# A change to a kernel

A Trainium2 kernel in raw Bass. Each change is traced through the code before it is run; then its result is given, and at the end why.

## The inputs

From the reference program:

~~~python
kernel_name = 'mk_xattn_seq_d1_seqx_r4_64a91f'
~~~

The reference program's inputs, by name, type and shape:

~~~text
x: float32 [16, 112, 320]
ctx_2048: float32 [16, 375, 512]
fside_S_0: float32 [112]
L0_xattn_W_q: float32 [320, 320]
L0_xattn_W_k: float32 [512, 320]
L0_xattn_W_v: float32 [512, 320]
L0_xattn_W_k_ip: float32 [512, 320]
L0_xattn_W_v_ip: float32 [512, 320]
L0_xattn_W_out: float32 [320, 320]
L0_xattn_b_out: float32 [320]
~~~

## The kernel

This version passes the check below. Parts that the changes do not touch are left out, as marked.

~~~python
import concourse.bass as bass
from concourse import mybir
from concourse.alu_op_type import AluOpType as ALU
from contextlib import ExitStack
F32 = mybir.dt.float32
F16 = mybir.dt.float16
ACT = mybir.ActivationFunctionType
AX = mybir.AxisListType
B, S, C = 16, 112, 320
T, E = 375, 512
NIP = 4
TX = T - NIP
H = 20
DH = C // H
P = 128
EC = E // P
CC = (C + P - 1) // P
# ... lines 18 to 20 left out
TROWS = [min(TC, TX - i * TC) for i in range(NT)]
VW = DH + 1 + NIP
NB = 18
HX = H - NB
XR = P - S
XP = S // XR
NBX = HX * XP
GROUPS = ((0, 6), (6, 12), (12, NBX), (NBX, NB))
BW = 2 * 2 * VW
META = 1 + NIP
EPS = 1e-12
SEM_SCALE = 0.5
W_UP = 64.0
# ... lines 34 to 42 stand in the diff
WHOLE = (PIECE_Q, PIECES_K[-1], PIECE_TURN_G)
MAKE_STEP, TAKE_STEP = {}, {}
for piece in range(NM):
# ... lines 46 to 48 left out
NX = EC + 1
PIECES_TEXT, PIECE_X = tuple(range(EC)), EC
# ... lines 51 to 64 left out
SOFT_LATER = 1
SOFT = len(SOFT_AT)
SOFT_NORMS, SOFT_ARGS = 4, 10
# ... lines 68 to 76 stand in the diff
    return next(n for n, (t0, t1) in enumerate(GROUPS) if t0 <= t < t1)
def column(t):
    return (t - GROUPS[group(t)][0]) * BW
def place(a, k):
    return START_ORDER.index(k) if a.n == 0 else k
def channels(j):
    return P if j < CC - 1 else CR
class Batch:
    def __init__(self, n, odd, pair):
        self.n, self.odd, self.pair = n, odd, pair
    def next(self):
        return Batch(self.n + 1, 1 - self.odd, self.pair + self.odd)
# ... lines 89 to 96 stand in the diff
        def sb(name, shape, dt=F32):
            return stack.enter_context(nc.sbuf_tensor(name, shape, dt))
        def ps(name, shape):
            return stack.enter_context(nc.psum_tensor(name, shape, F32))
        def sem(name):
            return stack.enter_context(nc.semaphore(name))
        ident = sb("ident", [P, P])
        ident_16 = sb("ident_16", [P, P], F16)
# ... lines 105 to 107 left out
        wq_sb = sb("wq_sb", [P, CC, CC * P])
        wo_sb = sb("wo_sb", [P, CC, C])
        wq_hi = sb("wq_hi", [P, CC, CC * P], F16)
        wq_lo = sb("wq_lo", [P, CC, CC * P], F16)
        wo_hi = sb("wo_hi", [P, CC, C], F16)
        wo_lo = sb("wo_lo", [P, CC, C], F16)
        w_raw = sb("w_raw", [P, EC, 4, C])
        w_hi = sb("w_hi", [P, EC, 2, C], F16)
        w_lo = sb("w_lo", [P, EC, 2, C], F16)
        wk_last = sb("wk_last", [P, EC, 2, CR], F16)
        ip_rows = sb("ip_rows", [B * NIP, E])
# ... lines 119 to 124 left out
        kip_hi = sb("kip_hi", [P, CC, NIP, B], F16)
        kip_lo = sb("kip_lo", [P, CC, NIP, B], F16)
        vip_rows = sb("vip_rows", [B * NIP, C])
        vip_diag = sb("vip_diag", [H * NIP, B, C])
        ctx_sb = sb("ctx_sb", [P, EC, T])
        x_sb = [sb(f"x_sb{i}", [S, C]) for i in range(2)]
        xt_sb = [sb(f"xt_sb{i}", [P, CC, S]) for i in range(2)]
        x_bias = [sb(f"x_bias{i}", [S, C]) for i in range(2)]
        text_hi = [sb(f"text_hi{i}", [P, EC, T_PAD], F16) for i in range(2)]
# ... lines 134 to 145 stand in the diff
        gram_2hi = sb("gram_2hi", [TC, 2, TX], F16)
        val = [sb(f"val{i}", [TC, NT, H, 2 * VW], F16) for i in range(2)]
        low = sb("low", [P, 4])
        prob = sb("prob", [P, 4, T])
        pT_hi = sb("pT_hi", [TC, 2, NT, S_PAD], F16)
        pT_lo = sb("pT_lo", [TC, 2, NT, S_PAD], F16)
        prob_16 = sb("prob_16", [P, 2, TX], F16)
        dual = sb("dual", [P, 2, TX])
        quad_junk = sb("quad_junk", [P, TX])
        raw = sb("raw", [P, H, BW])
        meta = [sb(f"meta{i}", [P, H, META]) for i in range(2)]
# ... lines 157 to 169 left out
        ps_score = [ps(f"ps_score{i}", [P, 512]) for i in range(2)]
# ... lines 171 to 174 left out
        s_w = [sem(f"s_w{i}") for i in range(4)]
        s_wq, s_wo, s_ip = sem("s_wq"), sem("s_wo"), sem("s_ip")
        s_small = sem("s_small")
        s_ctx, s_x = sem("s_ctx"), [sem(f"s_x{i}") for i in range(2)]
        s_xt = [sem(f"s_xt{i}") for i in range(2)]
        s_ctx0 = [sem(f"s_ctx0_{e}") for e in range(EC)]
        s_vip_out, s_vip_in = sem("s_vip_out"), sem("s_vip_in")
# ... lines 182 to 189 stand in the diff
        s_prep, s_prep_hi, s_prep_lo, s_part_lo = sem("s_prep"), sem("s_prep_hi"), sem("s_prep_lo"), sem("s_part_lo")
        s_split_hi, s_split_lo, s_split_pool = sem("s_split_hi"), sem("s_split_lo"), sem("s_split_pool")
        s_xbias, s_kip = sem("s_xbias"), sem("s_kip")
        s_score, s_low, s_prob = sem("s_score"), sem("s_low"), sem("s_prob")
        s_ip_score = sem("s_ip_score")
        s_pT, s_pT_hi, s_pT_lo = sem("s_pT"), sem("s_pT_hi"), sem("s_pT_lo")
        s_prob_16, s_dual = sem("s_prob_16"), sem("s_dual")
        s_gram, s_val, s_quad, s_half = sem("s_gram"), sem("s_val"), sem("s_quad"), sem("s_half")
        s_early = sem("s_early")
        s_vals, s_chain, s_soft, s_rn = sem("s_vals"), sem("s_chain"), sem("s_soft"), sem("s_rn")
        s_fin_exp, s_attn_hi = sem("s_fin_exp"), sem("s_attn_hi")
        s_text_out, s_fin, s_fin_ev = sem("s_text_out"), sem("s_fin"), sem("s_fin_ev")
        SETUP_BANKS = (ps_prep[0], ps_gram[0], ps_gram[1])
# ... lines 203 to 210 left out
        def load_rows(eng, dst, src, s):
            eng.dma_start(dst[:, 0:CC - 1, 0:C], src[0:(CC - 1) * P, :].rearrange("(c p) n -> p c n", p=P)).then_inc(s, 16)
            eng.dma_start(dst[0:CR, CC - 1, 0:C], src[(CC - 1) * P:C, :]).then_inc(s, 16)
        def load_context_weight(eng, i):
            eng.dma_start(w_raw[:, :, i, :], (w_k, w_v, w_k_ip, w_v_ip)[i].rearrange("(c p) n -> p c n", p=P)).then_inc(s_w[i], 16)
        def q_to_dram(eng, a, hl):
            eng.dma_start(q_bounce[a.odd, hl].rearrange("(c p) s -> p c s", p=P), (q_hi, q_lo)[hl][:, :, :]).then_inc(s_q_out[hl], 16)
        def k_to_dram(eng, a, hl):
            eng.dma_start(k_bounce[a.odd, hl].rearrange("(c p) t -> p c t", p=P), (k_hi, k_lo)[hl][:, :, :]).then_inc(s_k_out[hl], 16)
        def stack_q(eng, a, term):
            src, dst, p0 = q_bounce[a.odd, term // 2], q_st[a.odd], 32 * term
            eng.dma_start(dst[p0:p0 + DH, :, 0:S], src[0:NB * DH].rearrange("(t p) s -> p t s", p=DH)).then_inc(s_qst[a.odd], 16)
            for e in range(HX):
                eng.dma_start(dst[p0 + DH:p0 + 2 * DH, e * XP:(e + 1) * XP, S:P],
                              src[(NB + e) * DH:(NB + e + 1) * DH].rearrange("p (j c) -> p j c", c=XR)).then_inc(s_qst[a.odd], 16)
        def stack_k(eng, a, term):
            src, dst, p0 = k_bounce[a.odd, term % 2], k_st[a.odd], 32 * term
# ... lines 228 to 236 stand in the diff
                sp.wait_ge(s_split_hi, NX * (a.n - 1) + PIECES_TEXT[-1] + 1)
                sp.wait_ge(s_split_lo, len(DVE_PIECES) * a.n)
                sp.wait_ge(s_split_pool, len(POOL_PIECES) * a.n - 1)
                sp.dma_start(ctx_sb[:, :, :], ctx_t[a.n, :, :].rearrange("(c p) t -> p c t", p=P)).then_inc(s_ctx, 16)
            def load_xt(a):
                reached(sp, s_split_hi, NX * (a.n - 1))
                reached(sp, s_split_pool, len(POOL_PIECES) * (a.n - 1))
                sp.dma_start(xt_sb[a.odd][:, 0:CC - 1, :], x_t[a.n, 0:(CC - 1) * P, :].rearrange("(c p) s -> p c s", p=P)).then_inc(s_xt[a.odd], 16)
                sp.dma_start(xt_sb[a.odd][0:CR, CC - 1, :], x_t[a.n, (CC - 1) * P:C, :]).then_inc(s_xt[a.odd], 16)
# ... lines 246 to 248 left out
            def bounce_q(a):
                if a.n >= 2:
                    sp.wait_ge(s_qst[a.odd], STACKED * a.pair)
                sp.wait_ge(s_prep_hi, NM * a.n + place(a, PIECE_Q) + 1)
                q_to_dram(sp, a, 0)
                sp.wait_ge(s_prep_lo, NM * a.n + place(a, PIECE_Q) + 1)
                q_to_dram(sp, a, 1)
# ... lines 256 to 265 stand in the diff
                sp.wait_ge(s_stack, 1)
                sp.wait_ge(s_q_out[term // 2], 16 * (a.n + 1))
                stack_q(sp, a, term)
            def bring_k(a, term):
                reached(sp, s_score, NB * (a.n - 1))
# ... lines 271 to 313 stand in the diff
                for t in range(NB):
                    if turning and t == 0:
# ... lines 316 to 334 stand in the diff
        def _(pool):
            for x_ in xt_sb:
                nc.gpsimd.memset(x_[:, CC - 1, :], 0.0)
            nc.gpsimd.memset(wq_sb[:, 0:CC - 1, C:CC * P], 0.0)
            for w_ in (wq_sb, wo_sb):
# ... lines 340 to 343 left out
            nc.gpsimd.affine_select(out=ident[:, :], in_=ident[:, :], compare_op=ALU.not_equal, fill=1.0,
                                    base=0, pattern=[[-1, P]], channel_multiplier=1).then_inc(s_const, 1)
            for t_ in (*text_hi, *text_lo):
# ... lines 347 to 352 stand in the diff
                nc.gpsimd.memset(t_[:, CC - 1, :, :], 0.0)
            nc.gpsimd.memset(ident_16[:, :], 0.0).then_inc(s_fill, 1)
# ... lines 355 to 362 stand in the diff
            nc.gpsimd.memset(attn[:, C:CC * P], 0.0)
            nc.gpsimd.memset(prob[:, :, TX:T], 0.0)
# ... lines 365 to 370 stand in the diff
                reached(pool, s_fin_ev, NF * (a.n - 1))
                nc.gpsimd.tensor_tensor(x_bias[a.odd][:, :], x_sb[a.odd][:, :], bias_sb[:, :], ALU.add).then_inc(s_xbias, 1)
            def batch_k_ip(a):
                reached(pool, s_kst[1 - a.odd], STACKED * (a.last().pair + 1))
# ... lines 375 to 399 stand in the diff
                reached(pool, s_quad, g - 1)
                nc.gpsimd.tensor_tensor(dual[0:r, t % 2, :], prob[0:r, g % 4, 0:TX], prob_16[0:r, t % 2, :], ALU.subtract).then_inc(s_dual, 1)
            def sum_values(h0, h1):
                return nc.gpsimd.tensor_tensor(vals[:, h0:h1, :], raw[0:S, h0:h1, 0:VW], raw[0:S, h0:h1, VW:2 * VW], ALU.add)
            def inverse_roots(h0, h1):
                nc.gpsimd.tensor_tensor(nrm[:, 3, h0:h1], nrm[:, 2, h0:h1], minus_half[0:S, h0:h1], ALU.pow).then_inc(s_rn, 1)
# ... lines 406 to 414 left out
            def end(f, step):
                if step == VALS_STEP:
                    pool.wait_ge(s_half, len(GROUPS) * (f.n + 1))
                    pool.wait_ge(s_moved, MOVED * (f.n + 1))
                    sum_values(EARLY, H).then_inc(s_vals, 1)
# ... lines 420 to 422 left out
                if step == TEXT_OUT_STEP:
                    pool.wait_ge(s_vals, f.n + 1)
                    reached(pool, s_fin_ev, NF * f.n)
                    nc.gpsimd.tensor_tensor(text_out[:, :].rearrange("s (h d) -> s h d", d=DH), vals[:, :, 0:DH],
                                            rsum[:, :].unsqueeze(2).to_broadcast([S, H, DH]), ALU.mult).then_inc(s_text_out, 1)
# ... lines 428 to 450 left out
        def _(pe):
            def split3(dst, parts_l, parts_r, chunks, part=None):
                n, total = 0, 3 * chunks
                for c in range(chunks):
                    for a, b_ in ((0, 0), (0, 1), (1, 0)):
                        if part is None or c in part:
# ... lines 457 to 459 left out
            w = (w_hi, w_lo)
            def make(a, k, banks=ps_prep, half0=0, half1=2, at=0):
                bank = banks[place(a, k) % len(banks)]
                text = (text_hi[a.odd], text_lo[a.odd])
                part = range(half0 * EC // 2, half1 * EC // 2)
# ... lines 465 to 473 stand in the diff
                if k in PIECES_K:
                    j = k - PIECES_K[0]
                    m = channels(j)
                    if j < CC - 1:
                        last = split3(bank[:, 0:TX], lambda h_, e: w[h_][:, e, 0, j * P:(j + 1) * P],
                                      lambda h_, e: text[h_][:, e, 0:TX], EC, part)
                    else:
                        if isinstance(a.n, int) and a.n == 0:
                            pe.wait_ge(s_wk_last, 2)
# ... lines 483 to 491 left out
                elif k in PIECES_G:
                    i = PIECES_G.index(k)
                    m, n0 = TROWS[i], i * TC
                    hi, lo = text
# ... lines 496 to 509 left out
                else:
                    i = PIECES_V.index(k)
                    m, n0 = TROWS[i], i * TC
                    last = split3(bank[:, 0:C], lambda h_, e: text[h_][:, e, n0:n0 + P],
                                  lambda h_, e: w[h_][:, e, 1, :], EC, part)
                if half1 == 2:
                    last.then_inc(s_prep, 1)
            def scores(b, t):
                g = NB * b.n + t
                if t == 0:
                    pe.wait_ge(s_kst[b.odd], STACKED * (b.pair + 1))
# ... lines 521 to 527 stand in the diff
                pe.wait_ge(s_prob, g + 1)
                reached(pe, s_pT_lo, g)
                for i in range(NT):
                    last = nc.tensor.transpose(ps_pT[0:TC, i * r:(i + 1) * r], prob[0:r, g % 4, i * TC:(i + 1) * TC], ident[0:r, 0:r])
                last.then_inc(s_pT, 1)
            def products(b, t):
                g = NB * b.n + t
                if t == 0:
                    pe.wait_ge(s_prep_lo, NM * (b.n + 1))
# ... lines 537 to 541 left out
                def gram_part(i):
                    hi = pT_hi[0:TROWS[i], t % 2, i, :]
# ... lines 544 to 566 left out
            def finish(f, k, made):
                bank = ps_prep[(k + 1) % 2]
                pe.wait_ge(s_prep_lo, made)
                reached(pe, s_fin_ev, NF * f.n + k)
                if k == 0:
                    pe.wait_ge(s_soft, SOFT * (f.n + 1))
                    last = nc.tensor.transpose(bank[0:H * NIP, 0:S], fprob[:, :, :].rearrange("s h n -> s (h n)"), ident[0:S, 0:S])
                elif k == 1:
                    pe.wait_ge(s_vip_in, 16 * H)
                    last = nc.tensor.matmul(bank[0:S, 0:C], fprob_T[:, :], vip_diag[:, f.n, :] if isinstance(f.n, int)
                                            else vip_diag[:, bass.ds(f.n, 1), :].rearrange("p a c -> p (a c)"), start=True, stop=True)
                elif k == 2:
# ... lines 579 to 596 stand in the diff
            for j in range(CC):
                for e in range(EC):
# ... lines 599 to 606 stand in the diff
            scores(start, 1)
            pe.wait_ge(s_ipdiag, 1)
            pe.wait_ge(s_setup_ev, 2)
            nc.tensor.matmul(ps_prep[1][0:S, 0:64], ones[:, :], ip_diag[:, :], start=True, stop=True).then_inc(s_setup_pe, 1)
            pe.wait_ge(s_w[3], 16)
            for e in range(EC):
                last = nc.tensor.matmul(ps_val[0:64, 0:C], ip_T[:, e, :], w_raw[:, e, 3, :], start=(e == 0), stop=(e == EC - 1))
            last.then_inc(s_setup_pe, 1)
            make(start, PIECES_V[2], SETUP_BANKS)
            transposes(start, 0)
            scores(start, 2)
            pe.wait_ge(s_prep_lo, NM)
            pe.wait_ge(s_setup_ev, 4)
            def body(b, prepare, turning, finishing):
                for t in range(NB):
# ... lines 622 to 633 left out
                    if prepare and t in MAKE_STEP:
                        k, half0, half1 = MAKE_STEP[t]
# ... lines 636 to 641 left out
        def _(act):
            def split_hi(a, k, first=False):
# ... lines 644 to 655 left out
                last.then_inc(s_split_hi, 1)
            def make_hi(a, k, banks=ps_prep):
                bank = banks[place(a, k) % len(banks)]
                act.wait_ge(s_prep, NM * a.n + place(a, k) + 1)
                if k in PIECES_K:
                    j = k - PIECES_K[0]
                    if j == 0:
                        reached(act, s_kst[1 - a.odd], STACKED * (a.last().pair + 1))
                    m = channels(j)
                    last = nc.scalar.activation(k_hi[0:m, j, 0:TX], bank[0:m, 0:TX], ACT.Copy, scale=1.0 / W_UP)
                elif k == PIECE_Q:
                    reached(act, s_qst[1 - a.odd], STACKED * (a.last().pair + 1))
                    last = nc.scalar.activation(q_hi[:, :, :], bank[:, 0:CC * S].rearrange("p (c s) -> p c s", s=S),
                                                ACT.Copy, scale=-Q_SCALE / W_UP)
                elif k in PIECES_G:
                    i = PIECES_G.index(k)
                    m, n0 = TROWS[i], i * TC
                    if i == 0:
                        reached(act, s_val, NB * (a.n - 1))
                    if k == PIECE_TURN_G:
                        nc.scalar.activation(gram_hi[a.odd][:, 1, 0:TC], bank[0:TC, TURNED_G:G_DIAG].bitcast(F16)[:, 0:TC], ACT.Copy)
                    nc.scalar.activation(gram_hi[a.odd][0:m, i, n0:TX], bank[0:m, 0:TX - n0], ACT.Copy, scale=G_DOWN)
                    if i < NT - 1:
                        nc.scalar.activation(gram_2hi[0:m, i, n0 + m:TX], bank[0:m, m:TX - n0], ACT.Copy, scale=2 * G_DOWN)
                    last = nc.scalar.activation(val[a.odd][0:m, i, :, DH + 1:VW],
                                                bank[0:m, TX - n0:T - n0].unsqueeze(1).to_broadcast([m, H, NIP]), ACT.Copy, scale=G_DOWN)
                else:
                    i = PIECES_V.index(k)
                    m = TROWS[i]
                    last = nc.scalar.activation(val[a.odd][0:m, i, :, 0:DH], bank[0:m, 0:C].rearrange("p (h d) -> p h d", d=DH),
                                                ACT.Copy, scale=1.0 / W_UP)
                last.then_inc(s_prep_hi, 1)
            def exps(b, t):
# ... lines 689 to 695 left out
                nc.scalar.activation(meta[b.odd][0:r, t, 1:META], ps_score[t % 2][0:r, TX:T], ACT.Copy).then_inc(s_ip_score, 1)
# ... lines 697 to 701 left out
            def halve(b, t):
# ... lines 703 to 705 left out
                nc.scalar.activation(prob_16[0:r, t % 2, :], prob[0:r, g % 4, 0:TX], ACT.Copy, scale=0.5).then_inc(s_prob_16, 1)
# ... lines 707 to 720 left out
                nc.scalar.activation(attn_hi[:, :, :].rearrange("p c s -> p (c s)"), ps_prep[1][:, 0:CC * S], ACT.Copy).then_inc(s_attn_hi, 1)
            def store(f):
# ... lines 723 to 749 stand in the diff
            make_hi(start, PIECES_V[1], SETUP_BANKS)
            exps(start, 0)
            exps(start, 1)
            make_hi(start, PIECES_V[2], SETUP_BANKS)
# ... lines 754 to 756 left out
            split_weight(wo_hi[:, :, :], wo_sb[:, :, :], s_wo, 2)
            def body(b, prepare, turning, finishing):
# ... lines 759 to 783 left out
            def tail(b):
# ... lines 785 to 787 left out
                act.wait_ge(s_store, 16 * B)
            all_batches(body, tail)
        @block.vector
        def _(dve):
# ... lines 792 to 795 left out
            def split_lo(a, k):
                dve.wait_ge(s_split_hi, NX * a.n + k + 1)
                if k in PIECES_TEXT:
                    hi, lo = (t[a.odd][:, k, 0:T] for t in (text_hi, text_lo))
                    last = nc.vector.tensor_tensor(lo, ctx_sb[:, k, :], hi, ALU.subtract)
                else:
                    last = nc.vector.tensor_tensor(x_lo[:, :, :], xt_sb[a.odd][:, :, :], x_hi[:, :, :], ALU.subtract)
                last.then_inc(s_split_pool if k in POOL_PIECES else s_split_lo, 1)
            def make_lo(a, k, banks=ps_prep):
                bank = banks[place(a, k) % len(banks)]
                dve.wait_ge(s_prep_hi, NM * a.n + place(a, k) + 1)
                if k in PIECES_K:
                    j = k - PIECES_K[0]
                    m = channels(j)
                    if j == 0:
                        reached(dve, s_kst[1 - a.odd], STACKED * (a.last().pair + 1))
# ... lines 812 to 818 stand in the diff
                    last = low_part(q_lo[:, :, :], bank[:, 0:CC * S].rearrange("p (c s) -> p c s", s=S), -Q_SCALE / W_UP, q_hi[:, :, :])
                elif k in PIECES_G:
                    i = PIECES_G.index(k)
                    m, n0 = TROWS[i], i * TC
                    if i == 0:
                        reached(dve, s_val, NB * (a.n - 1))
                    g, gl, v = gram_hi[a.odd], gram_lo[a.odd], val[a.odd]
                    low_part(gl[0:m, i, n0:n0 + m], bank[0:m, 0:m], G_DOWN, g[0:m, i, n0:n0 + m]).then_inc(s_part_lo, 1)
                    if i < NT - 1:
                        low_part(gl[0:m, i, n0 + m:TX], bank[0:m, m:TX - n0], 2 * G_DOWN, gram_2hi[0:m, i, n0 + m:TX])
                    low_part(v[0:m, i, :, VW + DH + 1:2 * VW],
                             bank[0:m, TX - n0:T - n0].unsqueeze(1).to_broadcast([m, H, NIP]), G_DOWN, v[0:m, i, :, DH + 1:VW])
# ... lines 831 to 837 stand in the diff
                    m = TROWS[i]
                    last = low_part(val[a.odd][0:m, i, :, VW:VW + DH], bank[0:m, 0:C].rearrange("p (h d) -> p h d", d=DH),
                                    1.0 / W_UP, val[a.odd][0:m, i, :, 0:DH])
                last.then_inc(s_prep_lo, 1)
            def minimum(b, t):
# ... lines 843 to 845 left out
                nc.vector.tensor_reduce(low[0:r, g % 4:g % 4 + 1], ps_score[t % 2][0:r, 0:TX], AX.X, ALU.min).then_inc(s_low, 1)
            def probs_lo(b, t):
                g, r = NB * b.n + t, rows(t)
                dve.wait_ge(s_pT_hi, g + 1)
                nc.vector.tensor_tensor(pT_lo[:, t % 2, :, 0:r], ps_pT[0:TC, 0:NT * r].rearrange("p (c s) -> p c s", s=r),
                                        pT_hi[:, t % 2, :, 0:r], ALU.subtract).then_inc(s_pT_lo, 1)
            def quadratic(b, t):
# ... lines 853 to 858 left out
                nc.vector.tensor_tensor_reduce(out=quad_junk[0:r, :], in0=ps_gram[t % 2][0:r, 0:TX], in1=dual[0:r, t % 2, :], scale=1.0,
                                               scalar=0.0, op0=ALU.mult, op1=ALU.add,
                                               accum_out=meta[b.odd][0:r, t, 0:1]).then_inc(s_quad, 1)
# ... lines 862 to 876 left out
            def soft(f, k):
# ... lines 878 to 882 left out
                if k < SOFT_NORMS:
                    if k == 0:
                        dve.wait_ge(s_vals, f.n + 1)
                        dve.wait_ge(s_quad, NB * (f.n + 1))
                        dve.wait_ge(s_moved, MOVED * (f.n + 1))
# ... lines 888 to 915 left out
            def finish(f, k):
# ... lines 917 to 923 left out
                elif k == 2:
                    dve.wait_ge(s_attn_hi, f.n + 1)
                    hi, lo = (t[:, :, :].rearrange("p c s -> p (c s)") for t in (attn_hi, attn_lo))
                    last = nc.vector.tensor_tensor(lo, bank[:, 0:CC * S], hi, ALU.subtract)
                else:
                    reached(dve, s_store, 16 * f.n)
                    last = nc.vector.scalar_tensor_tensor(out=out_sb[:, :], in0=bank[0:S, 0:C], scalar=1.0 / W_UP, in1=x_bias[f.odd][:, :],
# ... lines 931 to 949 stand in the diff
            last.then_inc(s_setup_ev, 1)
            dve.wait_ge(s_setup_ev, 1)
            for m, c0, c1 in ((P, 0, CC - 1), (CR, CC - 1, CC)):
# ... lines 953 to 960 stand in the diff
            dve.wait_ge(s_chain, 1)
            nc.vector.tensor_scalar(ip_norm[:, 1:2], ip_norm[:, 0:1], EPS * EPS, None, ALU.max).then_inc(s_ipsq, 1)
            make_lo(start, PIECES_V[0], SETUP_BANKS)
            dve.wait_ge(s_pool_set, 2)
            nc.vector.tensor_scalar(ip_norm[:, 3:4], ip_norm[:, 2:3], SEM_SCALE / G_DOWN, None, ALU.mult).then_inc(s_chain, 1)
            dve.wait_ge(s_chain, 2)
            nc.vector.tensor_scalar(ip_diag[:, :], ident[0:64, 0:64], ip_norm[:, 3:4], None, ALU.mult).then_inc(s_ipdiag, 1)
            for k in range(NX):
# ... lines 969 to 973 left out
            nc.vector.tensor_copy(ip_inv[:, :, :].rearrange("s n b -> s (n b)"), ps_prep[1][0:S, 0:64]).then_inc(s_setup_ev, 1)
            dve.wait_ge(s_setup_pe, 3)
            nc.vector.tensor_copy(vip_rows[:, :], ps_val[0:64, 0:C]).then_inc(s_setup_ev, 1)
# ... lines 977 to 1016 left out
def kernel(**inputs):
# ... lines 1018 to 1023 left out
    ip = ctx[:, TX:, :].transpose(1, 0, 2).reshape(B * NIP, E)
# ... lines 1025 to 1034 left out
~~~

## The check

Each version is built for the chip and then run in the instruction-level simulator with its race detector on. The run must end, and the outputs must be finite and agree with the reference within bounds. A version can fail by a data race, a semaphore race, a deadlock, NaN or inf, wrong values, a read of memory that it has not written, or a refusal by the build. The simulator fills memory that was never written with NaN and refuses most reads of bytes that still belong to an earlier tile.

## Change 1, to the kernel above

~~~diff
--- before.py
+++ after.py
@@ -34,9 +34,9 @@
 G_DOWN = 1.0 / 64.0
 Q_SCALE = DH ** -0.5
 NM = 10
-PIECE_Q, PIECES_K, PIECES_V, PIECES_G = 0, (1, 2, 3), (5, 7, 8), (4, 6, 9)
+PIECES_K, PIECE_Q, PIECES_V, PIECES_G = (0, 1, 2), 3, (5, 7, 8), (4, 6, 9)
 PIECE_TURN_G = PIECES_G[-1]
-START_ORDER = (*PIECES_G, PIECE_Q, *PIECES_K, *PIECES_V)
+START_ORDER = (*PIECES_G[:2], PIECES_K[2], *PIECES_K[:2], PIECE_Q, PIECES_G[2], *PIECES_V)
 TURNED_G = 160
 G_DIAG = 384
 NL = 4
@@ -68,9 +68,16 @@
 EARLY_STEPS = 1 + SOFT_NORMS
 TEXT_OUT_STEP = 4
 K_IP_STEP, RESIDUAL_STEP = 1, 11
-Q_OUT_STEP, Q_IN_STEP, K_OUT_STEP, K_IN_STEP, MOVE_STEP, LOAD_X_STEP = 2, 4, 7, 9, 14, 13
+K_OUT_STEP, K_IN_STEP, Q_OUT_STEP, Q_IN_STEP, LOAD_X_STEP, MOVE_OUT_STEP, MOVE_IN_STEP = 6, 7, 8, 9, 12, 14, 15
+VIP_AT = {1: 4, 2: 4, 3: 4, 4: 3, 5: 3, 10: 1, 11: 1}
 S_PAD = P
 T_PAD = NT * P
+K_PITCH = T_PAD
+def last_key_piece(a):
+    return max(place(a, k) for k in PIECES_K)
+def part(a, k):
+    order = START_ORDER if a.n == 0 else range(NM)
+    return NL * a.n + [p for p in order if p in PIECES_G or p == PIECES_K[-1]].index(k) + 1
 def rows(t):
     return P if t < NBX else S
 def group(t):
@@ -89,8 +96,10 @@
     def last(self):
         return Batch(self.n - 1, 1 - self.odd, self.pair - (1 - self.odd))
 def build(nc, x, x_t, ctx_t, ip, ip_t, mask, w_q, w_k, w_v, w_k_ip, w_v_ip, w_out, b_out, out):
-    k_bounce = nc.dram_tensor("k_bounce", (2, 2, CC * P, T), F16, kind="Internal").ap()
+    k_bounce = nc.dram_tensor("k_bounce", (2, 2, CC * P, K_PITCH), F16, kind="Internal").ap()
     q_bounce = nc.dram_tensor("q_bounce", (2, 2, CC * P, S), F16, kind="Internal").ap()
+    raw_bounce = nc.dram_tensor("raw_bounce", (HX, XP, XR, 2 * VW), F32, kind="Internal").ap()
+    meta_bounce = nc.dram_tensor("meta_bounce", (HX, XP, XR, META), F32, kind="Internal").ap()
     scratch = nc.dram_tensor("v_ip_scratch", (B * NIP, C), F32, kind="Internal").ap()
     stack = ExitStack()
     with stack:
@@ -134,12 +143,12 @@
         text_lo = [sb(f"text_lo{i}", [P, EC, T_PAD], F16) for i in range(2)]
         x_hi = sb("x_hi", [P, CC, S], F16)
         x_lo = sb("x_lo", [P, CC, S], F16)
-        k_hi = sb("k_hi", [P, CC, T], F16)
-        k_lo = sb("k_lo", [P, CC, T], F16)
+        k_hi = sb("k_hi", [P, CC, K_PITCH], F16)
+        k_lo = sb("k_lo", [P, CC, K_PITCH], F16)
         q_hi = sb("q_hi", [P, CC, S], F16)
         q_lo = sb("q_lo", [P, CC, S], F16)
-        k_st = [sb("k_st0", [P, NB, T], F16),
-                w_raw[:, :, :, :].rearrange("p e i c -> p (e i c)").bitcast(F16)[:, 0:NB * T].rearrange("p (n t) -> p n t", t=T)]
+        k_st = [sb("k_st0", [P, NB, K_PITCH], F16),
+                w_raw[:, :, :, :].rearrange("p e i c -> p (e i c)").bitcast(F16)[:, 0:NB * K_PITCH].rearrange("p (n t) -> p n t", t=K_PITCH)]
         q_st = [sb(f"q_st{i}", [P, NB, P], F16) for i in range(2)]
         gram_hi = [sb(f"gram_hi{i}", [TC, NT, TX], F16) for i in range(2)]
         gram_lo = [sb(f"gram_lo{i}", [TC, NT, TX], F16) for i in range(2)]
@@ -182,8 +191,9 @@
         s_kst = [sem(f"s_kst{i}") for i in range(2)]
         s_qst = [sem(f"s_qst{i}") for i in range(2)]
         s_k_out, s_q_out = ([sem(f"s_{n}_out{i}") for i in range(2)] for n in "kq")
-        s_moved, s_store = sem("s_moved"), sem("s_store")
+        s_move_out, s_moved, s_store = sem("s_move_out"), sem("s_moved"), sem("s_store")
         s_zero, s_const, s_stack, s_wsplit_hi, s_wsplit_lo = (sem(n) for n in ("s_zero", "s_const", "s_stack", "s_wsplit_hi", "s_wsplit_lo"))
+        s_wsplit_pool = sem("s_wsplit_pool")
         s_wk_last = sem("s_wk_last")
         s_pool_set, s_fill, s_ipsq, s_ipdiag = sem("s_pool_set"), sem("s_fill"), sem("s_ipsq"), sem("s_ipdiag")
         s_setup_pe, s_setup_ev = sem("s_setup_pe"), sem("s_setup_ev")
@@ -228,9 +238,9 @@
             eng.dma_start(dst[p0:p0 + DH, :, :], src[0:NB * DH].rearrange("(t p) s -> p t s", p=DH)).then_inc(s_kst[a.odd], 16)
             for e in range(HX):
                 eng.dma_start(dst[p0 + DH:p0 + 2 * DH, e * XP:(e + 1) * XP, :],
-                              src[(NB + e) * DH:(NB + e + 1) * DH].unsqueeze(1).to_broadcast([DH, XP, T])).then_inc(s_kst[a.odd], 16)
+                              src[(NB + e) * DH:(NB + e + 1) * DH].unsqueeze(1).to_broadcast([DH, XP, K_PITCH])).then_inc(s_kst[a.odd], 16)
         STACKED = 16 * 4 * (1 + HX)
-        MOVED = 16 * 2 * XP
+        MOVED = 16 * 2
         @block.sync
         def _(sp):
             def load_ctx(a):
@@ -256,10 +266,10 @@
             def bounce_k(a):
                 if a.n >= 2:
                     sp.wait_ge(s_kst[a.odd], STACKED * a.pair)
-                sp.wait_ge(s_prep_hi, NM * a.n + place(a, PIECES_K[-1]) + 1)
+                sp.wait_ge(s_prep_hi, NM * a.n + last_key_piece(a) + 1)
                 sp.wait_ge(s_kip, a.n + 1)
                 k_to_dram(sp, a, 0)
-                sp.wait_ge(s_prep_lo, NM * a.n + place(a, PIECES_K[-1]) + 1)
+                sp.wait_ge(s_prep_lo, NM * a.n + last_key_piece(a) + 1)
                 k_to_dram(sp, a, 1)
             def bring_q(a, term):
                 reached(sp, s_score, NB * (a.n - 1))
@@ -271,43 +281,43 @@
                 sp.wait_ge(s_stack, 1 + a.odd)
                 sp.wait_ge(s_k_out[term % 2], 16 * (a.n + 1))
                 stack_k(sp, a, term)
-            def move_rows(b):
+            def rows_to_dram(b):
                 sp.wait_ge(s_half, len(GROUPS) * b.n + 3)
                 sp.wait_ge(s_quad, NB * b.n + NBX)
                 sp.wait_ge(s_ip_score, NB * b.n + NBX)
                 reached(sp, s_vals, b.n)
-                for j in range(XP):
-                    q0 = j * XR
-                    sp.dma_start(raw[q0:q0 + XR, NB:H, 0:2 * VW], raw[S:P, j:NBX:XP, 2 * VW:BW]).then_inc(s_moved, 16)
-                    sp.dma_start(meta[b.odd][q0:q0 + XR, NB:H, :], meta[b.odd][S:P, j:NBX:XP, :]).then_inc(s_moved, 16)
-            def spread_v_ip():
+                sp.dma_start(raw_bounce.rearrange("e j p w -> p (e j) w"), raw[S:P, 0:NBX, 2 * VW:BW]).then_inc(s_move_out, 16)
+                sp.dma_start(meta_bounce.rearrange("e j p w -> p (e j) w"), meta[b.odd][S:P, 0:NBX, :]).then_inc(s_move_out, 16)
+            def move_rows(b):
+                sp.wait_ge(s_move_out, 32 * (b.n + 1))
+                sp.dma_start(raw[0:S, NB:H, 0:2 * VW], raw_bounce.rearrange("e j p w -> (j p) e w")).then_inc(s_moved, 16)
+                sp.dma_start(meta[b.odd][0:S, NB:H, :], meta_bounce.rearrange("e j p w -> (j p) e w")).then_inc(s_moved, 16)
+            def bring_v_ip():
                 sp.wait_ge(s_setup_ev, 4)
                 sp.dma_start(scratch[:, :], vip_rows[:, :]).then_inc(s_vip_out, 16)
+            def spread_v_ip(h0, h1):
                 sp.wait_ge(s_vip_out, 16)
-                sp.wait_ge(s_pool_set, 1)
+                sp.wait_ge(s_pool_set, 2)
                 vip_view = scratch.rearrange("(n b) c -> n b c", n=NIP)
-                for h in range(H):
+                for h in range(h0, h1):
                     sp.dma_start(vip_diag[h * NIP:(h + 1) * NIP, :, h * DH:(h + 1) * DH],
                                  vip_view[:, :, h * DH:(h + 1) * DH]).then_inc(s_vip_in, 16)
             for e in range(EC):
                 sp.dma_start(ctx_sb[:, e, :], ctx_t[0, e * P:(e + 1) * P, :]).then_inc(s_ctx0[e], 16)
             sp.wait_ge(s_zero, 1)
             load_xt(Batch(0, 0, 0))
-            sp.dma_start(ip_rows[:, :], ip[:, :]).then_inc(s_ip, 16)
             sp.dma_start(ip_T[:, :, :], ip_t.rearrange("(c p) n -> p c n", p=P)).then_inc(s_ip, 16)
             load_context_weight(sp, 2)
             load_context_weight(sp, 1)
+            sp.dma_start(ip_rows[:, :], ip[:, :]).then_inc(s_ip, 16)
             load_xt(Batch(1, 1, 0))
             load_ctx(Batch(1, 1, 0))
+            bounce_k(Batch(0, 0, 0))
+            for term in (0, 2, 1, 3):
+                bring_k(Batch(0, 0, 0), term)
             load_context_weight(sp, 3)
             sp.dma_start(bias_sb[:, :], b_out.partition_broadcast(S)).then_inc(s_small, 16)
             sp.dma_start(mask_sb[:, :], mask.rearrange("(s a) -> s a", a=1)).then_inc(s_small, 16)
-            bounce_q(Batch(0, 0, 0))
-            for term in range(4):
-                bring_q(Batch(0, 0, 0), term)
-            bounce_k(Batch(0, 0, 0))
-            for term in (0, 2):
-                bring_k(Batch(0, 0, 0), term)
             load_rows(sp, wo_sb, w_out, s_wo)
             load_x(Batch(0, 0, 0))
             def body(b, prepare, turning, finishing):
@@ -316,19 +326,25 @@
                         load_ctx(b.next().next())
                         load_xt(b.next().next())
                     if b.n == 0 and t == 0:
-                        spread_v_ip()
+                        bring_v_ip()
+                    if b.n == 0 and t in VIP_AT:
+                        done = sum(VIP_AT[at] for at in VIP_AT if at < t)
+                        spread_v_ip(done, done + VIP_AT[t])
+                    if prepare and t == K_OUT_STEP:
+                        bounce_k(b.next())
+                    if prepare and t == K_IN_STEP:
+                        for term in (0, 2, 1, 3):
+                            bring_k(b.next(), term)
                     if prepare and t == Q_OUT_STEP:
                         bounce_q(b.next())
-                    if prepare and 0 <= t - Q_IN_STEP < 2:
-                        for term in range(2):
-                            bring_q(b.next(), 2 * (t - Q_IN_STEP) + term)
-                    if prepare and t == K_OUT_STEP:
-                        bounce_k(b.next())
-                    if prepare and 0 <= t - K_IN_STEP < 4:
-                        bring_k(b.next(), (0, 2, 1, 3)[t - K_IN_STEP])
+                    if prepare and t == Q_IN_STEP:
+                        for term in range(4):
+                            bring_q(b.next(), term)
                     if prepare and t == LOAD_X_STEP:
                         load_x(b.next())
-                    if t == MOVE_STEP:
+                    if t == MOVE_OUT_STEP:
+                        rows_to_dram(b)
+                    if t == MOVE_IN_STEP:
                         move_rows(b)
             all_batches(body, lambda b: None)
         @block.gpsimd
@@ -347,6 +363,7 @@
                 nc.gpsimd.memset(t_[:, :, T:T_PAD], 0.0)
             for k_ in (k_hi, k_lo):
                 nc.gpsimd.memset(k_[:, CC - 1, :], 0.0)
+                nc.gpsimd.memset(k_[:, 0:CC - 1, T:K_PITCH], 0.0)
             for t_ in (pT_hi, pT_lo):
                 nc.gpsimd.memset(t_[:, :, :, S:S_PAD], 0.0)
             for t_ in (kip_hi, kip_lo):
@@ -355,8 +372,7 @@
             pool.wait_ge(s_fill, 2)
             nc.gpsimd.affine_select(out=ident_16[:, :], in_=ident_16[:, :], compare_op=ALU.not_equal, fill=1.0,
                                     base=0, pattern=[[-1, P]], channel_multiplier=1).then_inc(s_const, 1)
-            for q_ in q_st:
-                nc.gpsimd.memset(q_[:, :, :], 0.0)
+            nc.gpsimd.memset(q_st[0][:, :, :], 0.0)
             nc.gpsimd.memset(k_st[0][:, NBX:NB, :], 0.0).then_inc(s_stack, 1)
             nc.gpsimd.memset(minus_half[:, :], -0.5)
             nc.gpsimd.memset(ones[:, :], 1.0)
@@ -365,6 +381,21 @@
             for v in val:
                 nc.gpsimd.memset(v[:, :, :, DH:DH + 1], 1.0)
                 nc.gpsimd.memset(v[:, :, :, VW + DH:VW + DH + 1], 0.0)
+            def split_weight(n, lo, raw, hi):
+                pool.wait_ge(s_wsplit_hi, n + 1)
+                nc.gpsimd.scalar_tensor_tensor(out=lo, in0=raw, scalar=W_UP, in1=hi, op0=ALU.mult, op1=ALU.subtract).then_inc(s_wsplit_pool, 1)
+            def split_lo(a, k):
+                pool.wait_ge(s_split_hi, NX * a.n + k + 1)
+                if k in PIECES_TEXT:
+                    hi, lo = (t[a.odd][:, k, 0:T] for t in (text_hi, text_lo))
+                    last = nc.gpsimd.tensor_tensor(lo, ctx_sb[:, k, :], hi, ALU.subtract)
+                else:
+                    last = nc.gpsimd.tensor_tensor(x_lo[:, :, :], xt_sb[a.odd][:, :, :], x_hi[:, :, :], ALU.subtract)
+                last.then_inc(s_split_pool, 1)
+            split_lo(Batch(0, 0, 0), PIECE_X)
+            split_weight(1, wq_lo[:, :, :], wq_sb[:, :, :], wq_hi[:, :, :])
+            split_weight(2, w_lo[:, :, 1, :], w_raw[:, :, 1, :], w_hi[:, :, 1, :])
+            nc.gpsimd.memset(q_st[1][:, :, :], 0.0)
             nc.gpsimd.memset(vip_diag[:, :, :], 0.0).then_inc(s_pool_set, 1)
             def residual(a):
                 pool.wait_ge(s_x[a.odd], 16 * (a.pair + 1))
@@ -375,25 +406,17 @@
                 for k_, ip in ((k_hi, kip_hi), (k_lo, kip_lo)):
                     last = nc.gpsimd.tensor_copy(k_[:, :, TX:T], ip[:, :, :, bass.ds(a.n, 1)].rearrange("p c n a -> p c (n a)"))
                 last.then_inc(s_kip, 1)
-            pool.wait_ge(s_setup_ev, 2)
-            batch_k_ip(Batch(0, 0, 0))
             pool.wait_ge(s_ipsq, 1)
             pool.wait_ge(s_pool_set, 1)
             nc.gpsimd.tensor_tensor(ip_norm[:, 2:3], ip_norm[:, 1:2], minus_half[0:B * NIP, 0:1], ALU.pow).then_inc(s_pool_set, 1)
             pool.wait_ge(s_small, 32)
             def clear_rows():
                 pool.wait_ge(s_wsplit_hi, 3)
-                pool.wait_ge(s_wsplit_lo, 3)
+                pool.wait_ge(s_wsplit_lo, 1)
+                pool.wait_ge(s_wsplit_pool, 2)
+                pool.wait_ge(s_wk_last, 2)
                 pool.wait_ge(s_setup_pe, 3)
                 nc.gpsimd.memset(k_st[1][:, NBX:NB, :], 0.0).then_inc(s_stack, 1)
-            def split_lo(a, k):
-                pool.wait_ge(s_split_hi, NX * a.n + k + 1)
-                if k in PIECES_TEXT:
-                    hi, lo = (t[a.odd][:, k, 0:T] for t in (text_hi, text_lo))
-                    last = nc.gpsimd.tensor_tensor(lo, ctx_sb[:, k, :], hi, ALU.subtract)
-                else:
-                    last = nc.gpsimd.tensor_tensor(x_lo[:, :, :], xt_sb[a.odd][:, :, :], x_hi[:, :, :], ALU.subtract)
-                last.then_inc(s_split_pool, 1)
             def duals(b, t):
                 g, r = NB * b.n + t, rows(t)
                 pool.wait_ge(s_prob_16, g + 1)
@@ -465,9 +488,8 @@
                 if half0 == 0:
                     reached(pe, s_prep_lo, NM * a.n + place(a, k) + 1 - len(banks))
                     reached(pe, s_fin_ev, NF * (a.n - 2) + sum(step <= at for step in FINISH_STEP))
-                if k == PIECE_Q:
+                if k in (*PIECES_K, PIECE_Q) and half0 == 0:
                     pe.wait_ge(s_split_pool, len(POOL_PIECES) * (a.n + 1))
-                if k == PIECES_K[0]:
                     pe.wait_ge(s_split_lo, len(DVE_PIECES) * (a.n + 1))
                 if k == PIECE_TURN_G and half0 == 0:
                     pe.wait_ge(s_prep_hi, NM * a.n + place(a, PIECES_G[1]) + 1)
@@ -521,7 +543,7 @@
                     pe.wait_ge(s_qst[b.odd], STACKED * (b.pair + 1))
                 reached(pe, s_prob, g - 1)
                 reached(pe, s_ip_score, g - 1)
-                nc.tensor.matmul(ps_score[t % 2][:, 0:T], q_st[b.odd][:, t, :], k_st[b.odd][:, t, :],
+                nc.tensor.matmul(ps_score[t % 2][:, 0:T], q_st[b.odd][:, t, :], k_st[b.odd][:, t, 0:T],
                                  start=True, stop=True).then_inc(s_score, 1)
             def transposes(b, t):
                 g, r = NB * b.n + t, rows(t)
@@ -579,18 +601,16 @@
                     for c in range(CC):
                         last = nc.tensor.transpose(bank[:, c * S:(c + 1) * S], attn[:, c * P:(c + 1) * P], ident[0:S, 0:S])
                 else:
-                    pe.wait_ge(s_wsplit_lo, 4)
+                    pe.wait_ge(s_wsplit_lo, 2)
                     last = split3(bank[0:S, 0:C], lambda h_, c: (attn_hi, attn_lo)[h_][:, c, :],
                                   lambda h_, c: (wo_hi, wo_lo)[h_][:, c, :], CC)
                 last.then_inc(s_fin, 1)
             start = Batch(0, 0, 0)
             pe.wait_ge(s_const, 2)
-            for k in PIECES_G:
+            for k in PIECES_G[:2]:
                 make(start, k, SETUP_BANKS)
             pe.wait_ge(s_wsplit_lo, 1)
-            make(start, PIECE_Q, SETUP_BANKS)
-            pe.wait_ge(s_wsplit_lo, 2)
-            for k in PIECES_K[:2]:
+            for k in (PIECES_K[2], PIECES_K[0]):
                 make(start, k, SETUP_BANKS)
             pe.wait_ge(s_ip, 32)
             pe.wait_ge(s_w[2], 16)
@@ -599,8 +619,11 @@
                     last = nc.tensor.matmul(ps_prep[1][0:channels(j), j * 64:(j + 1) * 64], w_raw[:, e, 2, j * P:j * P + channels(j)],
                                             ip_T[:, e, :], start=(e == 0), stop=(e == EC - 1))
             last.then_inc(s_setup_pe, 1)
-            make(start, PIECES_K[2], SETUP_BANKS)
-            pe.wait_ge(s_wsplit_lo, 3)
+            make(start, PIECES_K[1], SETUP_BANKS)
+            pe.wait_ge(s_wsplit_pool, 1)
+            make(start, PIECE_Q, SETUP_BANKS)
+            make(start, PIECES_G[2], SETUP_BANKS)
+            pe.wait_ge(s_wsplit_pool, 2)
             for k in PIECES_V[:2]:
                 make(start, k, SETUP_BANKS)
             scores(start, 0)
@@ -723,27 +746,34 @@
                 act.wait_ge(s_fin_ev, NF * (f.n + 1))
                 act.dma_start(out[f.n, :, :], out_sb[:, :]).then_inc(s_store, 16)
             act.wait_ge(s_zero, 1)
+            load_context_weight(act, 0)
             load_rows(act, wq_sb, w_q, s_wq)
-            load_context_weight(act, 0)
             start = Batch(0, 0, 0)
             def split_weight(hi, raw, s, loads):
                 act.wait_ge(s, 16 * loads)
                 nc.scalar.activation(hi, raw, ACT.Copy, scale=W_UP).then_inc(s_wsplit_hi, 1)
-            for k in range(NX):
+            for k in (*PIECES_TEXT, PIECE_X):
                 split_hi(start, k, first=True)
-            split_weight(wq_hi[:, :, :], wq_sb[:, :, :], s_wq, 2)
-            make_hi(start, PIECES_G[0], SETUP_BANKS)
             split_weight(w_hi[:, :, 0, :], w_raw[:, :, 0, :], s_w[0], 1)
             nc.scalar.activation(wk_last[:, :, 0, :], w_raw[:, :, 0, C - CR:C], ACT.Copy, scale=W_UP).then_inc(s_wk_last, 1)
-            for k in PIECES_G[1:]:
+            for k in PIECES_G[:2]:
                 make_hi(start, k, SETUP_BANKS)
-            for k in (PIECE_Q, *PIECES_K):
+            split_weight(wq_hi[:, :, :], wq_sb[:, :, :], s_wq, 2)
+            make_hi(start, PIECES_K[2], SETUP_BANKS)
+            make_hi(start, PIECES_K[0], SETUP_BANKS)
+            split_weight(w_hi[:, :, 1, :], w_raw[:, :, 1, :], s_w[1], 1)
+            for k in (PIECES_K[1], PIECE_Q):
                 make_hi(start, k, SETUP_BANKS)
-            split_weight(w_hi[:, :, 1, :], w_raw[:, :, 1, :], s_w[1], 1)
+            act.wait_ge(s_prep_hi, place(start, PIECE_Q) + 1)
+            q_to_dram(act, start, 0)
+            make_hi(start, PIECES_G[2], SETUP_BANKS)
+            act.wait_ge(s_prep_lo, place(start, PIECE_Q) + 1)
+            q_to_dram(act, start, 1)
             act.wait_ge(s_stack, 1)
-            act.wait_ge(s_k_out[1], 16)
-            for term in (1, 3):
-                stack_k(act, start, term)
+            for hl in range(2):
+                act.wait_ge(s_q_out[hl], 16)
+                for term in (2 * hl, 2 * hl + 1):
+                    stack_q(act, start, term)
             make_hi(start, PIECES_V[0], SETUP_BANKS)
             for k in range(NX):
                 split_hi(Batch(1, 1, 0), k)
@@ -812,7 +842,7 @@
                     last = low_part(k_lo[0:m, j, 0:TX], bank[0:m, 0:TX], 1.0 / W_UP, k_hi[0:m, j, 0:TX])
                     if k == PIECES_K[-1]:
                         last.then_inc(s_part_lo, 1)
-                        dve.wait_ge(s_part_lo, NL * (a.n + 1) if a.n == 0 else NL * a.n + 1)
+                        dve.wait_ge(s_part_lo, part(a, k))
                         last = add_part(k_lo[0:m, j, 0:TX], bank[m:2 * m, 0:TX], 1.0 / W_UP)
                 elif k == PIECE_Q:
                     reached(dve, s_qst[1 - a.odd], STACKED * (a.last().pair + 1))
@@ -831,7 +861,7 @@
                     if k == PIECE_TURN_G:
                         nc.vector.tensor_copy(g[0:m, 2, 0:2 * TC].rearrange("p (i t) -> p i t", t=TC),
                                               bank[0:m, TURNED_G:G_DIAG].bitcast(F16)[:, P:3 * P].rearrange("p (i t) -> p i t", t=P)[:, :, 0:TC])
-                    dve.wait_ge(s_part_lo, NL * a.n + i + (1 if a.n == 0 else 2))
+                    dve.wait_ge(s_part_lo, part(a, k))
                     last = add_part(gl[0:m, i, n0:n0 + m], bank[0:m, G_DIAG:G_DIAG + m], 2 * G_DOWN)
                 else:
                     i = PIECES_V.index(k)
@@ -931,19 +961,15 @@
                                                           op0=ALU.mult, op1=ALU.add)
                 last.then_inc(s_fin_ev, 1)
             start = Batch(0, 0, 0)
-            for k in range(NX):
+            for k in PIECES_TEXT:
                 split_lo(start, k)
             def split_weight(n, lo, raw, hi):
                 dve.wait_ge(s_wsplit_hi, n + 1)
                 low_part(lo, raw, W_UP, hi).then_inc(s_wsplit_lo, 1)
-            split_weight(0, wq_lo[:, :, :], wq_sb[:, :, :], wq_hi[:, :, :])
-            make_lo(start, PIECES_G[0], SETUP_BANKS)
-            split_weight(1, w_lo[:, :, 0, :], w_raw[:, :, 0, :], w_hi[:, :, 0, :])
+            split_weight(0, w_lo[:, :, 0, :], w_raw[:, :, 0, :], w_hi[:, :, 0, :])
             low_part(wk_last[:, :, 1, :], w_raw[:, :, 0, C - CR:C], W_UP, w_hi[:, :, 0, C - CR:C]).then_inc(s_wk_last, 1)
-            for k in (*PIECES_G[1:], PIECE_Q):
+            for k in (*PIECES_G[:2], PIECES_K[2], PIECES_K[0]):
                 make_lo(start, k, SETUP_BANKS)
-            make_lo(start, PIECES_K[0], SETUP_BANKS)
-            make_lo(start, PIECES_K[1], SETUP_BANKS)
             dve.wait_ge(s_setup_pe, 1)
             for m, c0, c1 in ((P, 0, CC - 1), (CR, CC - 1, CC)):
                 last = nc.vector.tensor_copy(kip_hi[0:m, c0:c1, :, :].rearrange("p c n b -> p (c n b)"), ps_prep[1][0:m, c0 * 64:c1 * 64])
@@ -953,8 +979,12 @@
                 last = nc.vector.tensor_tensor(kip_lo[0:m, c0:c1, :, :].rearrange("p c n b -> p (c n b)"), ps_prep[1][0:m, c0 * 64:c1 * 64],
                                                kip_hi[0:m, c0:c1, :, :].rearrange("p c n b -> p (c n b)"), ALU.subtract)
             last.then_inc(s_setup_ev, 1)
-            make_lo(start, PIECES_K[2], SETUP_BANKS)
-            split_weight(2, w_lo[:, :, 1, :], w_raw[:, :, 1, :], w_hi[:, :, 1, :])
+            dve.wait_ge(s_setup_ev, 2)
+            for k_, ip_ in ((k_hi, kip_hi), (k_lo, kip_lo)):
+                last = nc.vector.tensor_copy(k_[:, :, TX:T], ip_[:, :, :, 0])
+            last.then_inc(s_kip, 1)
+            for k in (PIECES_K[1], PIECE_Q, PIECES_G[2]):
+                make_lo(start, k, SETUP_BANKS)
             dve.wait_ge(s_ip, 32)
             nc.vector.tensor_tensor_reduce(out=ip_sq[:, :], in0=ip_rows[:, :], in1=ip_rows[:, :], scale=1.0, scalar=0.0,
                                            op0=ALU.mult, op1=ALU.add, accum_out=ip_norm[:, 0:1]).then_inc(s_chain, 1)
~~~

### Trace

1. The diff in order.
 - Constants: K pieces become 0, 1, 2 and Q becomes 3. `START_ORDER` becomes 4, 6, 2, 0, 1, 3, 9, 5, 7, 8. New steps, `VIP_AT`, `K_PITCH`, `last_key_piece`, `part`.
 - DRAM: `k_bounce` is widened; `raw_bounce` and `meta_bounce` are new. SBUF: `k_hi`, `k_lo`, `k_st` are widened.
 - Semaphores: `s_move_out` and `s_wsplit_pool` are new; `MOVED` is 32.
 - Sync: `rows_to_dram`/`move_rows`, a split v_ip spread, batch 0 K bounced early.
 - Pool: pitch memset, `q_st[1]` memset moved later, `split_lo` of `PIECE_X` and two weight splits moved to Pool, waits in `clear_rows`.
 - PE: new waits and start order. ACT: new order, issues batch 0 Q DMAs. DVE: text splits only, writes batch 0 k_ip, `part` waits.

2. Start order against banks. Places: G 4→0, 6→1, K 2→2, 0→3, 1→4, Q→5, G 9→6, V→7, 8, 9. PE, ACT and DVE each run G0, G1, K2, K0, K1, Q, G2, V0, V1, V2, so the cumulative `s_prep`, `s_prep_hi`, `s_prep_lo` agree. Bank is place % 3; K0 at place 3 waits `s_prep_lo` ≥ 1. The k_ip matmul uses `ps_prep[1]`, outside `SETUP_BANKS`. Closed.

3. `part`. Batch 0 filters to 4, 6, 2, 9, giving 1, 2, 3, 4; later batches give 2, 4, 6, 9. DVE increments in those orders. `last_key_piece` is 4 for batch 0 and 2 later, so `bounce_k` waits 5 and NM·n+3. Right.

4. Pitch. With `T_PAD` = NT·128 = 384, are columns 375 to 383 written? `memset(k_[:, 0:CC - 1, T:K_PITCH])` and the full memset of chunk CC-1 cover them, ahead of `s_fill` and `s_const` 2, which PE awaits. `k_st[1]` needs 18·384 = 6912 halves of the 10240 in `w_raw`. Closed.

5. Weight splits. ACT raises `s_wsplit_hi` as w_k 1, wq 2, w_v 3. DVE's index 0 waits 1; Pool's 1 and 2 wait 2 and 3. PE awaits `s_wsplit_lo` 1 before K, `s_wsplit_pool` 1 before Q, 2 before V. `clear_rows` awaits all readers of `w_raw`, `s_wk_last` 2 and `s_setup_pe` 3 included. The Pool `scalar_tensor_tensor` touches only SBUF; the Trainium skill does not rule it out.

6. Does moving the `q_st[1]` memset past the first `s_stack` increment expose `stack_q` of batch 1, whose wait is only `s_stack` 1? Sync runs `bring_k(b.next())` at step 7 before `bring_q` at step 9, and that waits `s_stack` 2. Pool raises the second after `pool.wait_ge(s_pool_set, 1)`, which follows the memset in every core. Closed by that chain.

7. Batch 0 k_ip on DVE: `dve.wait_ge(s_setup_ev, 2)` precedes both copies; shapes are [128, 3, 4] on each side. Pool's next `s_kip` increment follows `s_kst[0]`, which follows the first. Ordered.

8. Row moves. HX = 2, XP = 7, XR = 16. `"e j p w -> p (e j) w"` is [16, 14, w] and matches `raw[S:P, 0:14, 2VW:BW]`; `"e j p w -> (j p) e w"` is [112, 2, w]. Reload waits 32·(n+1). Can batch n+1 overwrite `raw_bounce` while batch n is read? `reached(sp, s_vals, b.n)` follows Pool's wait on `s_moved` = 32·(f.n+1), so both reads have landed. Closed. `VIP_AT` sums to 20 = H, and `s_pool_set` 2 includes the `vip_diag` memset.

9. ACT's Q path: it waits `s_prep_hi` 6, `s_prep_lo` 6, `s_stack` 1 and `s_q_out`, all raised without needing later ACT work. No cycle found: Pool's w_v split needs only K2 and K0 evacuated, which need `PIECE_X`, already issued on Pool.

10. `PIECE_X` on Pool. Before, DVE ran `for k in range(NX): split_lo(start, k)`, raising `s_split_pool` for pool pieces in order with X last. Now DVE runs `PIECES_TEXT`, and Pool raises `s_split_pool` for X. Nothing orders the two: Pool's X waits `s_split_hi` ≥ 5 only, and DVE's text piece 3 waits `s_split_hi` ≥ 4.

11. Who waits on a partial count of that semaphore? `load_ctx` of batch 1 has `sp.wait_ge(s_split_pool, len(POOL_PIECES) * a.n - 1)`, which means every pool piece but X, relying on X being last. The other waits are `s_split_hi` ≥ 4 and `s_split_lo` ≥ `len(DVE_PIECES)`. The definition of `POOL_PIECES` is left out. Yet Pool's `split_lo` has a branch for `PIECES_TEXT`, and the `- 1` has a use only if text is in the tuple.

12. Take two pool pieces, one text and X; the wait is then for 1. Before, 1 could only be DVE's text piece. Now either that or Pool's X can meet it. If X arrives first, Sync issues the DMA into all of `ctx_sb` while DVE may still read `ctx_sb[:, k, :]` for the text piece. If that piece is not the last text piece, the `s_split_lo` count covers the data by DVE order. The long Pool memsets make X late in practice; timing is not an order.

13. PE's new waits use the full counts, so K and Q are sound whichever engine is first. The G waits are partly unseen.

14. The riskiest change is X's increment moved to an unordered engine while a count-minus-one wait on the same semaphore remains. Orders, shapes and other counts held. The forecast is a semaphore race at batch 1's context load, with the data race on `ctx_sb` behind it; the unseen tuple leaves room for a pass.

Verdict before the run: it fails with a semaphore race (chance of passing: 30 in 100).

### Result

The version was refused by the build.

~~~text
ValueError: I-1337: Engine Pool is invalid for TensorScalarPtr instruction. Must be DVE. A scalar_tensor_tensor runs only on the Vector engine (DVE), and the compiler refuses the program. Use nc.vector.scalar_tensor_tensor
  line 1062, in kernel: build(nc, *args)
  line 350, in build: @block.gpsimd
  line 396, in _: split_weight(1, wq_lo[:, :, :], wq_sb[:, :, :], wq_hi[:, :, :])
  line 386, in split_weight: nc.gpsimd.scalar_tensor_tensor(out=lo, in0=raw, scalar=W_UP, in1=hi, op0=ALU.mult, op1=ALU.subtract).then_inc(s_wsplit_pool, 1)
~~~

## Trying a fix

The build refuses Pool as the engine of a TensorScalarPtr instruction, the form that `scalar_tensor_tensor` takes. The change added the line: Pool's `split_weight` calls `nc.gpsimd.scalar_tensor_tensor`, and the call with index 1, for `wq_lo`, is the first to be built. The call with index 2, for `w_lo[:, :, 1, :]`, has the same fault. A repair must write both low halves with the scale by `W_UP` on an engine that accepts it, and still raise `s_wsplit_pool` to 1 and then 2, which PE and `clear_rows` await. `low_part` on DVE already does this for index 0. Two plain Pool instructions would need a scaled intermediate and another wait. The DVE `split_weight` can take the semaphore as an argument, so every waiting line and the other Pool work stay.

~~~diff
--- before.py
+++ after.py
@@ -382,7 +382,4 @@
                 nc.gpsimd.memset(v[:, :, :, DH:DH + 1], 1.0)
                 nc.gpsimd.memset(v[:, :, :, VW + DH:VW + DH + 1], 0.0)
-            def split_weight(n, lo, raw, hi):
-                pool.wait_ge(s_wsplit_hi, n + 1)
-                nc.gpsimd.scalar_tensor_tensor(out=lo, in0=raw, scalar=W_UP, in1=hi, op0=ALU.mult, op1=ALU.subtract).then_inc(s_wsplit_pool, 1)
             def split_lo(a, k):
                 pool.wait_ge(s_split_hi, NX * a.n + k + 1)
@@ -394,6 +391,4 @@
                 last.then_inc(s_split_pool, 1)
             split_lo(Batch(0, 0, 0), PIECE_X)
-            split_weight(1, wq_lo[:, :, :], wq_sb[:, :, :], wq_hi[:, :, :])
-            split_weight(2, w_lo[:, :, 1, :], w_raw[:, :, 1, :], w_hi[:, :, 1, :])
             nc.gpsimd.memset(q_st[1][:, :, :], 0.0)
             nc.gpsimd.memset(vip_diag[:, :, :], 0.0).then_inc(s_pool_set, 1)
@@ -964,11 +959,12 @@
             for k in PIECES_TEXT:
                 split_lo(start, k)
-            def split_weight(n, lo, raw, hi):
+            def split_weight(n, lo, raw, hi, s=s_wsplit_lo):
                 dve.wait_ge(s_wsplit_hi, n + 1)
-                low_part(lo, raw, W_UP, hi).then_inc(s_wsplit_lo, 1)
+                low_part(lo, raw, W_UP, hi).then_inc(s, 1)
             split_weight(0, w_lo[:, :, 0, :], w_raw[:, :, 0, :], w_hi[:, :, 0, :])
             low_part(wk_last[:, :, 1, :], w_raw[:, :, 0, C - CR:C], W_UP, w_hi[:, :, 0, C - CR:C]).then_inc(s_wk_last, 1)
             for k in (*PIECES_G[:2], PIECES_K[2], PIECES_K[0]):
                 make_lo(start, k, SETUP_BANKS)
+            split_weight(1, wq_lo[:, :, :], wq_sb[:, :, :], wq_hi[:, :, :], s_wsplit_pool)
             dve.wait_ge(s_setup_pe, 1)
             for m, c0, c1 in ((P, 0, CC - 1), (CR, CC - 1, CC)):
@@ -986,4 +982,5 @@
             for k in (PIECES_K[1], PIECE_Q, PIECES_G[2]):
                 make_lo(start, k, SETUP_BANKS)
+            split_weight(2, w_lo[:, :, 1, :], w_raw[:, :, 1, :], w_hi[:, :, 1, :], s_wsplit_pool)
             dve.wait_ge(s_ip, 32)
             nc.vector.tensor_tensor_reduce(out=ip_sq[:, :], in0=ip_rows[:, :], in1=ip_rows[:, :], scale=1.0, scalar=0.0,
~~~

No printed Pool line issues the refused instruction now. On DVE, index 1 needs only ACT's second weight split, and index 2 follows G2, before PE's V pieces need it, so no cycle appears. The counts 1 and 2 on `s_wsplit_pool` stay, and no space is added. The build refusal hid the run, so the `s_split_pool` race of steps 10 to 12 may show, depending on the left-out `POOL_PIECES`. That is the main risk. Chance of passing: 50 in 100.

The patched version failed with a semaphore race.

~~~text
SemaphoreRace: Pool (I-1335) increments semaphore 149:s_split_pool from 2 to 3 and is not ordered after PE (I-2653)'s wait for it >= 1, which can be met by DVE (I-16070) (incremented it to 1) and also by this update: on hardware the wait may pass after either.
~~~

### A second try, on top of the first

The first fault is gone: the program builds, and a fault it hid now shows. Steps 10 and 11 named its source, X's `s_split_pool` increment on Pool, unordered against DVE's, though not this PE wait. DVE raises the count to 1, which meets PE's wait for at least 1, likely one of the left-out waits of a G piece. Pool's X takes the count from 2 to 3, so two pool text pieces precede it here, yet X waits only for `s_split_hi` and could supply that 1. `load_ctx` of batch 1, waiting for one less than the full count, has the same flaw. X's increment must follow both DVE increments, as before the change. A Pool wait for `len(POOL_PIECES) - 1` before batch 0's X supplies that for both waits and leaves X on Pool.

~~~diff
--- before.py
+++ after.py
@@ -390,4 +390,5 @@
                     last = nc.gpsimd.tensor_tensor(x_lo[:, :, :], xt_sb[a.odd][:, :, :], x_hi[:, :, :], ALU.subtract)
                 last.then_inc(s_split_pool, 1)
+            pool.wait_ge(s_split_pool, len(POOL_PIECES) - 1)
             split_lo(Batch(0, 0, 0), PIECE_X)
             nc.gpsimd.memset(q_st[1][:, :, :], 0.0)
~~~

With three pool pieces the new wait is for 2, which only DVE's two text pieces can supply. X's increment then follows every increment that a wait for 1 or 2 counted, so it no longer races. DVE's text splits come first in its stream and need nothing from Pool after this point, so no cycle is seen. No space is added. A further race in the reordered start or the row moves may still be hidden. Chance of passing: 66 in 100.

The patched version passed the check.

The pass shows the two edits suffice together; the patched version was not run on a chip. Both cure their faults. The first gives up part of the change, since DVE takes back both weight splits, and leaves `s_wsplit_pool` raised by DVE. The second orders X behind DVE's two text increments, giving up that overlap. The second try says that X's increment must follow both DVE increments, which is stricter than the rule: an increment ordered after the waits themselves would also be safe. That PE's wait belongs to a G piece was a guess at left-out lines. The tuple `POOL_PIECES` is left out as well, so its length of three was inferred from the message's count from 2 to 3.

## Why change 1 failed

Two faults lay in the change. The first is an opcode rule, which comes from the build's message: `scalar_tensor_tensor` runs only on DVE. Before the change DVE did the weight splits through `low_part`, so the rule was never met.

The second is a rule of counts. An increment that a wait for at least a count did not count, and that could meet that wait in place of one it counted, is safe only when it is ordered after the wait, or after the increments that the wait counted. Before the change DVE's one loop over `range(NX)` made every batch 0 increment of `s_split_pool`, with X last, so program order supplied this.

The trace in hindsight. Step 5 went wrong. It met the failing line and closed it with "The Pool `scalar_tensor_tensor` touches only SBUF; the Trainium skill does not rule it out." That tested only memory access, which does not settle whether Pool accepts the opcode. The printed kernel gave a warning: every Pool compute call printed in full before the change is `memset`, `affine_select`, `tensor_tensor` or `tensor_copy`, while `scalar_tensor_tensor` appears under `nc.vector`.

Steps 10 to 12 led step 14 and the verdict to forecast a semaphore race on `s_split_pool`. The build refusal hid it, and the first try's run showed it. The semaphore and X's unordered increment were right. The place was not the one forecast: the message names a wait on PE, where step 14 named batch 1's context load. Step 13 left that side open with "The G waits are partly unseen." Step 12 took one text piece beside X as its case; the run's count from 2 to 3 shows two increments before X's.

To carry over. When a change moves work from DVE to Pool, check each opcode for legality on Pool as well as its memory operands; the message shows that `scalar_tensor_tensor` builds only on DVE. Then check each semaphore that the moved work raises: where another engine still raises it too, an increment that a wait for a partial count does not count, but that could meet that wait in place of one it counts, must be ordered after that wait, or after the increments that the wait counted.
